# A change to a kernel

A Trainium2 kernel in raw Bass. Each change is traced through the code before it is run; then its result is given, and at the end why.

## The inputs

The reference program's inputs, by name, type and shape:

~~~text
x: float32 [4, 512, 512]
ctx_1024: float32 [4, 512, 256]
L0_attn_weight_qkv: float32 [768, 512]
L0_attn_weight_proj: float32 [512, 512]
L0_xattn_in_proj_w: float32 [512, 256]
L0_xattn_conv_w: float32 [512, 4]
L0_xattn_conv_b: float32 [512]
L0_xattn_x_proj_w: float32 [48, 512]
L0_xattn_dt_proj_w: float32 [512, 16]
L0_xattn_dt_proj_b: float32 [512]
L0_xattn_A_log: float32 [512, 16]
L0_xattn_D: float32 [512]
L0_ffn_lut: float32 [16]
L0_ffn_gate_idx: int32 [1376, 512]
L0_ffn_up_idx: int32 [1376, 512]
L0_ffn_down_idx: int32 [512, 1376]
~~~

## The kernel

This version passes the check below. Parts that the changes do not touch are left out, as marked.

~~~python
import concourse.bass as bass
from concourse import mybir
from contextlib import ExitStack
S, L, H = 4, 512, 512
QT, HD = 4, 32
DM, DI, DS, DR, TAPS = 256, 512, 16, 16, 4
P = 128
LQ = L // S
# ... lines 9 to 15 stand in the diff
FT = -(-F // P)
FLAST = F - (FT - 1) * P
EPS = 1e-5
MASKED = -1e30
def decoder_kernel(nc, xT, x, ctxT, wqkvT, wpT, ipT, chan, xpT, dtT, lut, idx, ident_c, headsum_c, spread_c,
# ... lines 21 to 23 left out
    x1_scratch = nc.dram_tensor("x1_scratch", [S, L, H], f32, kind="Internal").ap()
# ... lines 25 to 30 left out
    with top:
        def sem(name, ctx=top):
            return ctx.enter_context(nc.semaphore(name))
        ident = top.enter_context(nc.sbuf_tensor("ident", [P, P], f32))
        banks = top.enter_context(nc.psum_tensor("banks", [P, 8, 512], f32))
# ... lines 36 to 45 left out
def stage1(nc, top, ident, banks, ln, xT, x, ctxT, wqkvT, wpT, ipT, chan, xpT, dtT, ident_c, x1_scratch,
# ... lines 47 to 51 left out
    with ctx:
        def sb(name, shape, dt=f32):
            return ctx.enter_context(nc.sbuf_tensor(name, shape, dt))
        def sem(name):
            return ctx.enter_context(nc.semaphore(name))
        NH = 4 * QT
        wqkv = sb("wqkv", [P, HT, 6 * P])
        wp = sb("wp", [P, QT, H])
# ... lines 60 to 68 left out
        kv = sb("kv", [P, S, 2 * P])
        prod_a = sb("prod_a", [P, 4, H])
        prod_b = sb("prod_b", [P, 3, H])
        score = sb("score", [P, S, S, NH])
        prob = sb("prob", [P, S, S, NH])
        rowmax = sb("rowmax", [P, S, NH])
        rowsum = sb("rowsum", [P, S, NH])
        rowinv = sb("rowinv", [P, S, NH])
# ... lines 77 to 83 stand in the diff
        duT = sb("duT", [P, 2, S, DI])
        scaled = sb("scaled", [P, 2, S, DI])
        crep = sb("crep", [P, CR, L])
        decay = sb("decay", [P, DR_RING, L])
        state = sb("state", [P, GR, ET, L])
        b_rows, c_rows, dt_ones = bc_dt[0:DS, :], bc_dt[DS:2 * DS, :], bc_dt[2 * DS:3 * DS + 1, :]
        log_term = conv_in[:, :, TAPS - 1:]
        conv_w = lambda et, j: ch[:, et, j:j + 1]
# ... lines 92 to 105 stand in the diff
             "inv_ready prob_ready pv_step att_out attT_ready proj_out res_ready stat_ready mv_ready ve_ready "
             "rstd_ready mean_rstd_ready shift_ready x1_ready c_stored x1_out y_out").split()]
        added = [sem(f"added{r}") for r in range(GR)]
# ... lines 109 to 155 stand in the diff
            return added[g % GR], 16 * sum(i % DS != 1 for i in range(g % GR, g + 1, GR))
# ... lines 157 to 173 stand in the diff
                def load_ctx(m):
                    if m:
                        sp.wait_ge(inproj_out, ET * m)
                    sp.dma_start(ctx_sb[:], ctxT.rearrange("(t p) (b l) -> p t b l", p=P, b=S)[:, :, m, :])\
# ... lines 178 to 184 stand in the diff
                        sp.dma_start(xT_sb[:, t], source).then_inc(xT_in, 16)
                def load_x(c):
                    if c:
                        sp.wait_ge(x1_out, 16 * c)
                    sp.dma_start(x_sb[:], x.rearrange("s (c p) h -> p s c h", p=P)[:, :, c, :]).then_inc(x_in, 16)
                def store_c(m):
                    sp.wait_ge(bc_ready, m + 1)
# ... lines 192 to 200 left out
                def store_x1(c):
                    sp.wait_ge(x1_ready, S * c + S)
                    sp.dma_start(x1_scratch.rearrange("s (c p) h -> p s c h", p=P)[:, :, c, :], x_sb[:])\
                        .then_inc(x1_out, 16)
# ... lines 205 to 207 left out
                def store_first_odd(m):
                    sp.wait_ge(hc_ready, UN * m + 2 * ET)
                    sp.dma_start(y2_rows[:, m], group(DS * m + 1)).then_inc(odd_first, 16)
# ... lines 211 to 217 stand in the diff
                    repeat_c(g)
                store_skip(0)
                for b in range(S):
                    for n in range(DS):
# ... lines 222 to 238 stand in the diff
                        if n == 2:
                            store_first_odd(b)
                store_x1(S - 1)
# ... lines 242 to 244 left out
            def _(pe):
                mm = nc.tensor.matmul
                def in_proj(m, et, bank):
                    if et == 0:
                        pe.wait_ge(ctx_in, 16 * m + 16)
                    for t in range(DM // P):
                        last = mm(banks[:, bank, :], ip[:, t, et * P:(et + 1) * P], ctx_sb[:, t, :],
                                  start=t == 0, stop=t == DM // P - 1)
                    last.then_inc(inproj_out, 1)
                def convolve(m, et, bank):
# ... lines 255 to 258 left out
                    for j in range(TAPS):
                        last = mm(banks[:, bank, :], conv_diag[:, et, j, :], conv_in[:, et, j:j + L],
                                  start=j == 0, stop=j == TAPS - 1)
                    last.then_inc(conv_out, 1)
                def project_kv(c, s, bank):
# ... lines 264 to 266 left out
                    for t in range(HT):
                        last = mm(banks[:, bank, 0:2 * P], xT_sb[:, t, s, :], wqkv[:, t, QT * P:6 * P],
                                  start=t == 0, stop=t == HT - 1)
                    last.then_inc(kv_out, 1)
                def project_q(c, s, bank):
                    for t in range(HT):
                        last = mm(banks[:, bank, :], xT_sb[:, t, s, :], wqkv[:, t, 0:QT * P],
                                  start=t == 0, stop=t == HT - 1)
                    last.then_inc(q_out, 1)
                def x_proj(m, bank):
                    pe.wait_ge(w_in, 16 * N_W)
                    pe.wait_ge(u_ready, ET * m + ET)
                    for et in range(ET):
                        last = mm(banks[0:3 * DS, bank, :], xp_w[:, et, :], u[:, et, :],
                                  start=et == 0, stop=et == ET - 1)
                    last.then_inc(xproj_out, 1)
                def b_transposed(m, bank):
                    pe.wait_ge(bc_ready, m + 1)
                    for lc in range(S):
                        last = nc.tensor.transpose(banks[:, bank, lc * DS:(lc + 1) * DS],
# ... lines 287 to 292 left out
                def u_transposed(m, lc, bank):
                    pe.wait_ge(u_ready, ET * m + ET)
                    for et in range(ET):
                        last = nc.tensor.transpose(banks[:, bank, et * P:(et + 1) * P],
                                                   u[:, et, lc * LQ:(lc + 1) * LQ], ident[:])
                    last.then_inc(uT_out, 1)
                def delta_transposed(m, lc, bank):
                    pe.wait_ge(delta_ready, ET * m + ET)
                    for et in range(ET):
                        last = nc.tensor.transpose(banks[:, bank, et * P:(et + 1) * P],
                                                   delta[:, m % 2, et, lc * LQ:(lc + 1) * LQ], ident[:])
# ... lines 304 to 319 stand in the diff
                    if kind == "expneg":
                        return
                    if bank_freed(job):
                        pe.wait_ge(*bank_freed(job))
                    bank = bank_of(job)
                    if kind == "in":
                        in_proj(m, i, bank)
                    elif kind == "conv":
                        convolve(m, i, bank)
# ... lines 329 to 338 left out
                    elif kind == "uT":
                        u_transposed(m, i, bank)
                    elif kind == "dT":
                        delta_transposed(m, i, bank)
                    elif kind == "att":
                        attention_transposed(m, i, bank)
                    else:
                        project(m, i, bank)
                def input_transposed(k):
# ... lines 348 to 355 stand in the diff
                    last.then_inc(dbu_out, 1)
                pe.wait_ge(ip_in, 16)
                pe.wait_ge(ident_in, 16)
                for job in RAMP_JOBS:
                    do_job(job)
                for k in range(UNITS):
                    input_transposed(k)
                    for job in jobs_of(k // UN, k // ET % DS, k % ET):
                        do_job(job)
            @block.scalar
            def _(act):
# ... lines 367 to 378 stand in the diff
                    if et == 0 and m:
                        act.wait_ge(conv_out, ET * m)
                        act.wait_ge(delta_ready, ET * m)
                    act.wait_ge(inproj_out, ET * m + et + 1)
                    A(conv_in[:, et, TAPS - 1:], banks[:, bank_of(("in", m, et)), :], ACT.Copy).then_inc(xp_ready, 1)
                def silu_u(m):
                    if m:
                        act.wait_ge(y_init, 16 * m)
                    for et in range(ET):
                        act.wait_ge(conv_out, ET * m + et + 1)
                        A(u[:, et, :], banks[:, bank_of(("conv", m, et)), :], ACT.Silu, bias=conv_b(et))\
                            .then_inc(u_ready, 1)
                    nc.scalar.preload_act_table_set("natural_log_exp_and_others")
# ... lines 392 to 397 stand in the diff
                    if m:
                        act.wait_ge(c_stored, 16 * m)
                        act.wait_ge(bt_out, m)
                        act.wait_ge(dt_out, ET * m)
                    act.wait_ge(xproj_out, m + 1)
                    if m == 0:
                        act.wait_ge(setup_done, 4)
                    A(bc_dt[0:3 * DS, :], banks[0:3 * DS, bank_of(("xp", m, 0)), :], ACT.Copy).then_inc(bc_ready, 1)
                def keep_bt(m):
                    act.wait_ge(bt_out, m + 1)
                    A(BT[:, m % 2].rearrange("p c n -> p (c n)"), banks[:, bank_of(("bt", m, 0)), 0:S * DS], ACT.Copy)\
                        .then_inc(bt_ready, 1)
                def softplus_parts(m, pair):
                    for et in pair:
# ... lines 412 to 414 left out
                        A(log_term[:, et, :], banks[:, bank_of(("dt", m, et)), :], ACT.Abs).then_inc(abs_ready, 1)
                    for et in pair:
                        act.wait_ge(abs_ready, ET * m + et + 1)
                        if bank_freed(("expneg", m, et)):
                            act.wait_ge(*bank_freed(("expneg", m, et)))
                        A(banks[:, bank_of(("expneg", m, et)), :], log_term[:, et, :], ACT.Exp, scale=-1.0)\
                            .then_inc(expneg_ready, 1)
                    for et in pair:
                        act.wait_ge(expneg_ready, ET * m + et + 1)
# ... lines 424 to 434 stand in the diff
                    for et in range(ET):
                        A(u[:, et, :], u[:, et, :], ACT.Copy, scale=skip_d(et)).then_inc(skip_ready, 1)
                def exp_scores(c):
                    act.wait_ge(sub_ready, c + 1)
                    A(prob[:], prob[:], ACT.Exp, scale=float(HD) ** -0.5).then_inc(exp_ready, 1)
# ... lines 440 to 448 stand in the diff
                        A(x_sb[:, s, :], x_sb[:, s, :], ACT.Identity, bias=shift[:, s:s + 1], scale=rstd[:, s:s + 1])\
                            .then_inc(x1_ready, 1)
                def scale_input(g):
                    m, n = divmod(g, DS)
                    if n == 0:
                        act.wait_ge(duT_ready, S * m + S)
                        act.wait_ge(bt_ready, m + 1)
                    if g >= 2:
                        act.wait_ge(dbu_out, ET * (g - 2) + ET)
                    for lc in range(S):
                        A(scaled[:, g % 2, lc, :], duT[:, m % 2, lc, :], ACT.Copy, scale=BT[:, m % 2, lc, n:n + 1])\
                            .then_inc(scaled_ready, 1)
                def decays(g):
                    m, n = divmod(g, DS)
                    for et in range(ET):
                        k = ET * g + et
                        if n == 0:
                            act.wait_ge(delta_ready, ET * m + et + 1)
                        if k >= DR_RING:
                            act.wait_ge(scan_ready, k - DR_RING + 1)
                        A(decay[:, k % DR_RING, :], delta[:, m % 2, et, :], ACT.Exp, scale=negA[:, et, n:n + 1])\
                            .then_inc(decay_ready, 1)
# ... lines 471 to 543 stand in the diff
                def head_products(c, i):
                    buf = prod_a if i in (3, 1) else prod_b
                    if i == S - 1:
                        dve.wait_ge(kv_ready, S * c + S)
# ... lines 548 to 555 stand in the diff
                                    .to_broadcast(shape),
                                    kv[:, 0:i + 1, 0:P].unsqueeze(2).to_broadcast(shape), ALU.mult)\
# ... lines 558 to 570 stand in the diff
                    dve.wait_ge(exp_ready, c + 1)
                    V.tensor_reduce(rowsum[:], prob[:].rearrange("p i j h -> p i h j"), AX.X, ALU.add)\
                        .then_inc(sum_ready, 1)
                    dve.wait_ge(sum_ready, c + 1)
                    V.reciprocal(rowinv[:], rowsum[:]).then_inc(inv_ready, 1)
                def softplus(m, pair):
                    x = lambda et: banks[:, bank_of(("dt", m, et)), :]
                    t = lambda et: banks[:, bank_of(("expneg", m, et)), :]
                    full = lambda et: delta[:, m % 2, et, :]
                    for et in pair:
                        if et == 0 and m >= 2:
                            dve.wait_ge(decay_ready, UN * (m - 1))
                        dve.wait_ge(log_ready, ET * m + et + 1)
                        V.tensor_scalar(full(et), t(et), 1.0, -1.0, ALU.add, ALU.add).then_inc(rounded_ready, 1)
                    for et in pair:
                        dve.wait_ge(rounded_ready, ET * m + et + 1)
                        V.tensor_tensor(t(et), t(et), full(et), ALU.subtract).then_inc(rest_ready, 1)
                    for et in pair:
                        V.scalar_tensor_tensor(log_term[:, et, :], x(et), 0.0, log_term[:, et, :], ALU.max, ALU.add)\
                            .then_inc(base_ready, 1)
                    for et in pair:
                        dve.wait_ge(base_ready, ET * m + et + 1)
# ... lines 593 to 603 stand in the diff
                    if s == S - 1:
                        dve.wait_ge(x_in, 16 * c + 16)
                        if c:
                            dve.wait_ge(shift_ready, c)
                    V.tensor_tensor(x_sb[:, s, :], banks[:, bank_of(("proj", c, s)), :], x_sb[:, s, :], ALU.add)\
                        .then_inc(res_ready, 1)
                    dve.wait_ge(res_ready, S * c + nth(s) + 1)
                    V.bn_stats(stats[:, s, :], x_sb[:, s, :]).then_inc(stat_ready, 1)
                    dve.wait_ge(stat_ready, S * c + nth(s) + 1)
                    V.bn_aggr(meanvar[:, s, :], stats[:, s, :]).then_inc(mv_ready, 1)
                def scan(k):
# ... lines 615 to 617 left out
                    dve.wait_ge(dbu_out, k + 1)
                    dve.wait_ge(decay_ready, k + 1)
# ... lines 620 to 626 stand in the diff
                for et in range(ET):
                    for j in range(TAPS):
                        V.tensor_scalar(conv_diag[:, et, j, :], ident[:], conv_w(et, j), None, ALU.mult)\
                            .then_inc(diag_ready, 1)
# ... lines 631 to 654 stand in the diff
                    for n in range(DS):
# ... lines 656 to 675 stand in the diff
                                residual(b, res_at[at])
            @block.gpsimd
            def _(pool):
                G = nc.gpsimd
                def softmax_difference(c):
                    pool.wait_ge(max_ready, c + 1)
                    if c:
                        pool.wait_ge(pv_step, N_PV * c)
                    G.tensor_tensor(prob[:], score[:], rowmax[:].unsqueeze(2).to_broadcast([P, S, S, NH]),
# ... lines 685 to 689 left out
                def weighted_values(c, at):
                    i, j = PV[at]
                    buf = prod_a if i in (3, 1) else prod_b
                    if at == 0:
                        pool.wait_ge(prob_ready, c + 1)
                    if i < 2 and j == 0:
                        pool.wait_ge(att_out, S * c + nth(i + 2) + 1)
                    shape = [P, QT, 4, HD]
                    G.tensor_tensor(buf[:, j, :].rearrange("p (t g d) -> p t g d", t=QT, d=HD),
                                    prob[:, i, j, :].rearrange("p (t g) -> p t g", g=4).unsqueeze(3)
                                    .to_broadcast(shape),
                                    kv[:, j, P:2 * P].rearrange("p (g d) -> p g d", d=HD).unsqueeze(1)
                                    .to_broadcast(shape), ALU.mult).then_inc(pv_step, 1)
# ... lines 703 to 736 left out
                for b in range(S):
                    more = b + 1 < S
                    c = b + 1
                    for n in range(DS):
                        for et in range(ET):
                            at = (n, et)
                            k = UN * b + ET * n + et
# ... lines 744 to 766 stand in the diff
def stage234(nc, top, ident, banks, ln, lut, idx, x1_scratch, y_scratch, x2_scratch, wd_scratch, out):
    f32, f32r, i32 = mybir.dt.float32, mybir.dt.float32r, mybir.dt.int32
# ... lines 769 to 771 left out
    with ctx:
        def sb(name, shape, dt=f32):
            return ctx.enter_context(nc.sbuf_tensor(name, shape, dt))
        def sem(name):
            return ctx.enter_context(nc.semaphore(name))
        table = sb("table", [P, 16])
# ... lines 778 to 839 left out
        with nc.Block() as block:
# ... lines 841 to 893 left out
            def _(pe):
                mm = nc.tensor.matmul
                def residual(b):
                    pe.wait_ge(x1_in[b], 16)
                    for lt in range(4):
# ... lines 899 to 903 left out
                        for et in range(4):
                            last = mm(banks[:, 2 + lt, et * P:(et + 1) * P], yb[b][:, et, lt * P:(lt + 1) * P],
                                      ident[:], start=False, stop=et == 3)
                        last.then_inc(sum_out, 1)
                def x2_over(b):
                    pe.wait_ge(x2_ready, b * 4 + 4)
                    for ht in range(4):
                        if b:
                            pe.wait_ge(x2lo_ready, b * 4 + ht - (1 if b == 3 and ht >= 2 else 3))
                        for lt in range(4):
                            last = nc.tensor.transpose(banks[:, X2T_BANK(b, ht), lt * P:(lt + 1) * P],
                                                       x1b[b][:, lt, ht * P:(ht + 1) * P], ident[:])
                        last.then_inc(x2T_out, 1)
                def gate_up(f, par, blocks=range(TB), first=False):
                    pe.wait_ge(wlo_ready, f * 2 + 2)
                    for tb in blocks:
# ... lines 920 to 927 left out
                        for w in range(2):
                            for t in range(HT):
                                for n, (ws, xs) in enumerate(((0, 0), (0, 1), (1, 0))):
                                    last = mm(banks[:, 2 * tb + w, :], wgu[:, par, w, ws, t * P:(t + 1) * P],
# ... lines 932 to 944 left out
                def down(bank, f, hi, lo):
                    rows = P if f < FT - 1 else FLAST
                    for n, (h, w) in enumerate(((hi, wd[0]), (hi, wd[1]), (lo, wd[0]))):
                        last = mm(banks[:, bank, :], h[0:rows], w[0:rows, f, :],
# ... lines 949 to 951 left out
                for f in range(FT):
                    pe.wait_ge(wdlo_ready, f + 1)
                    pe.wait_ge(hglo_ready, f + 1)
                    for t in range(GT):
                        last = down(t, f, *[hg[f % 2][s][:, t * P:(t + 1) * P] for s in range(2)])
# ... lines 957 to 1232 left out
    wqkv = arr("L0_attn_weight_qkv").reshape(4, QT + 2, HD, H)
    wp = arr("L0_attn_weight_proj").reshape(H, 4, QT, HD)
# ... lines 1235 to 1237 left out
    xp = arr("L0_xattn_x_proj_w")
# ... lines 1239 to 1278 left out
~~~

## The check

Each version is built for the chip and then run in the instruction-level simulator with its race detector on. The run must end, and the outputs must be finite and agree with the reference within bounds. A version can fail by a data race, a semaphore race, a deadlock, NaN or inf, wrong values, a read of memory that it has not written, or a refusal by the build. The simulator fills memory that was never written with NaN and refuses most reads of bytes that still belong to an earlier tile.

## Change 1, to the kernel above

~~~diff
--- before.py
+++ after.py
@@ -9,7 +9,7 @@
 ET = DI // P
 HT = H // P
 CR = 4
-DR_RING = 4
+DR_RING = 8
 GR = 4
 NB = 4
 F = 1376
@@ -77,7 +77,6 @@
         attT = sb("attT", [P, S, QT, LQ])
         conv_in = sb("conv_in", [P, ET, TAPS - 1 + L])
         u = sb("u", [P, ET, L])
-        uT = sb("uT", [P, S, DI])
         delta = sb("delta", [P, 2, ET, L])
         bc_dt = sb("bc_dt", [4 * DS, L])
         BT = sb("BT", [P, 2, S, DS])
@@ -92,14 +91,14 @@
         conv_b = lambda et: ch[:, et, TAPS:TAPS + 1]
         skip_d = lambda et: ch[:, et, TAPS + 2:TAPS + 3]
         a_log = ch[:, :, TAPS + 3:TAPS + 3 + DS]
-        (ip_in, ch_in, ident_in, wqkv_in, w_in, ctx_in, xT_in, x_in, negA_ready, setup_done, diag_ready, half_ready,
+        (ip_in, ch_in, ident_in, wqkv_in, wp_in, w_in, ctx_in, xT_in, x_in, negA_ready, setup_done, mask_ready, diag_ready, half_ready,
          inproj_out, xp_ready, conv_out, u_ready, xproj_out, bc_ready, bt_out, bt_ready, dt_out, abs_ready, expneg_ready, log_ready,
          rounded_ready, rest_ready, base_ready, delta_ready, uT_out,
          uT_ready, deltaT_out, duT_ready, scaled_ready, decay_ready, dbu_out, scan_ready, hc_ready, skip_ready, y_init,
          odd_first, kv_out, kv_ready, q_out, prod_ready, score_ready, max_ready, sub_ready, exp_ready, sum_ready,
          inv_ready, prob_ready, pv_step, att_out, attT_ready, proj_out, res_ready, stat_ready, mv_ready, ve_ready,
          rstd_ready, mean_rstd_ready, shift_ready, x1_ready, c_stored, x1_out, y_out) = [sem(n) for n in (
-             "ip_in ch_in ident_in wqkv_in w_in ctx_in xT_in x_in negA_ready setup_done diag_ready half_ready "
+             "ip_in ch_in ident_in wqkv_in wp_in w_in ctx_in xT_in x_in negA_ready setup_done mask_ready diag_ready half_ready "
              "inproj_out xp_ready conv_out u_ready xproj_out bc_ready bt_out bt_ready dt_out abs_ready expneg_ready log_ready rounded_ready rest_ready base_ready delta_ready uT_out "
              "uT_ready deltaT_out duT_ready scaled_ready decay_ready dbu_out scan_ready hc_ready skip_ready y_init "
              "odd_first kv_out kv_ready q_out prod_ready score_ready max_ready sub_ready exp_ready sum_ready "
@@ -109,47 +108,52 @@
         crep_in = [sem(f"crep_in{r}") for r in range(CR)]
         UN = DS * ET
         UNITS = S * UN
-        N_W = 4
-        DOWN = (3, 2, 1, 0)
+        N_W = 3
+        DOWN = (3, 2, 1)
+        N_ROW = len(DOWN)
         nth = lambda s: S - 1 - s
         PV = [(i, j) for i in DOWN for j in range(i + 1)]
         N_PV = len(PV)
         pv_done = lambda i: sum(k + 1 for k in DOWN if k >= i)
         DT_JOBS = lambda m: [(kind, m, e + d) for e in (0, 2) for kind in ("dt", "expneg") for d in (0, 1)]
         RAMP_JOBS = ([("in", 0, et) for et in range(ET)] + [("conv", 0, et) for et in range(ET)]
-                     + [("kv", 0, s) for s in range(S)] + [("xp", 0, 0), ("q", 0, 3), ("bt", 0, 0)]
-                     + DT_JOBS(0) + [("q", 0, 2)]
-                     + [("uT", 0, lc) for lc in range(S)] + [("dT", 0, lc) for lc in range(S)]
-                     + [("q", 0, 1), ("q", 0, 0)])
-        EARLY_ATT = {(1, 0): 3, (1, 2): 2}
-        LATE_ATT = {(0, 1): 2, (2, 0): 1, (2, 2): 0}
-        JOBS_AT = {(0, 2): ("in", 0), (0, 3): ("in", 1), (1, 1): ("in", 2), (1, 3): ("in", 3),
-                   (2, 1): ("kv", 0), (2, 3): ("kv", 1), (3, 0): ("kv", 2), (3, 1): ("kv", 3),
-                   (3, 3): ("conv", 0), (4, 0): ("conv", 1), (4, 2): ("conv", 2), (5, 0): ("conv", 3),
-                   (5, 3): ("q", 3), (6, 1): ("xp", 0), (6, 3): ("q", 2),
-                   (7, 0): ("bt", 0), (7, 1): ("q", 1), (7, 2): ("q", 0), (8, 0): ("dt", 0), (8, 1): ("dt", 1), (9, 2): ("dt", 2), (9, 3): ("dt", 3),
-                   (10, 2): ("uT", 0), (10, 3): ("uT", 1), (11, 0): ("uT", 2), (11, 1): ("uT", 3),
-                   (11, 3): ("dT", 0), (12, 1): ("dT", 1), (12, 2): ("dT", 2), (12, 3): ("dT", 3),
-                   (15, 2): ("att", 3)}
-        PROJ_AT = {(12, 0): 3, (13, 0): 2, (13, 3): 1, (14, 2): 0}
-        LAST_PROJ_AT = {(3, 0): 3, (3, 2): 2, (4, 0): 1, (4, 2): 0}
+                     + [("kv", 0, 0), ("xp", 0, 0), ("kv", 0, 1), ("kv", 0, 2)] + DT_JOBS(0)
+                     + [("bt", 0, 0), ("kv", 0, 3)] + [("uT", 0, lc) for lc in range(S)] + [("q", 0, 3)]
+                     + [("dT", 0, lc) for lc in range(S)] + [("q", 0, 2), ("q", 0, 1)])
+        NEXT_AT = {(0, 0): ("in", 0), (0, 1): ("in", 1), (0, 2): ("in", 2), (0, 3): ("in", 3),
+                   (4, 2): ("kv", 0), (4, 3): ("kv", 1), (6, 0): ("kv", 2), (6, 1): ("kv", 3),
+                   (7, 1): ("uT", 2), (7, 2): ("uT", 3), (8, 0): ("dt", 0), (8, 1): ("dt", 1),
+                   (10, 0): ("dt", 2), (10, 1): ("dt", 3), (12, 0): ("q", 3), (12, 1): ("q", 2), (12, 2): ("q", 1),
+                   (12, 3): ("dT", 0), (13, 0): ("dT", 1), (13, 1): ("dT", 2), (13, 2): ("dT", 3)}
+        ALSO_AT = {(2, 2): ("conv", 0), (2, 3): ("conv", 1), (3, 0): ("conv", 2), (3, 1): ("conv", 3),
+                   (4, 1): ("xp", 0), (6, 1): ("bt", 0), (7, 0): ("uT", 0)}
+        THEN_AT = {(7, 0): ("uT", 1)}
+        ATT_ORDER = (3, 0, 2, 1)
+        ATT_AT = {(2, 0): 3, (2, 1): 0, (4, 1): 2, (6, 0): 1}
+        LAST_ATT_AT = {(2, 1): 3, (2, 2): 0, (3, 2): 2, (4, 3): 1}
+        att_nth = ATT_ORDER.index
+        PROJ_AT = {(14, 1): 3, (14, 2): 2, (14, 3): 1, (15, 0): 0}
+        LAST_PROJ_AT = {(5, 0): 3, (5, 2): 2, (6, 0): 1, (6, 2): 0}
         def jobs_of(b, n, et):
             out = []
-            if b == 0 and (n, et) in EARLY_ATT:
-                out.append(("att", 0, EARLY_ATT[n, et]))
-            if (n, et) in LATE_ATT and (b or n):
-                out.append(("att", b, LATE_ATT[n, et]))
-            if b + 1 < S and (n, et) in JOBS_AT:
-                kind, i = JOBS_AT[n, et]
-                out.append((kind, b + 1, i))
-                if kind == "dt" and i % 2:
-                    out += [("expneg", b + 1, i - 1), ("expneg", b + 1, i)]
+            att_at = ATT_AT if b + 1 < S else LAST_ATT_AT
+            if (n, et) in att_at:
+                out.append(("att", b, att_at[n, et]))
+            if b + 1 < S:
+                for table in (ALSO_AT, NEXT_AT, THEN_AT):
+                    if (n, et) in table:
+                        kind, i = table[n, et]
+                        out.append((kind, b + 1, i))
+                        if kind == "dt" and i % 2:
+                            out += [("expneg", b + 1, i - 1), ("expneg", b + 1, i)]
             proj_at = PROJ_AT if b + 1 < S else LAST_PROJ_AT
             if (n, et) in proj_at:
                 out.append(("proj", b, proj_at[n, et]))
             return out
         ORDERED = RAMP_JOBS + [job for b in range(S) for n in range(DS) for et in range(ET) for job in jobs_of(b, n, et)]
-        bank_of = lambda job: NB + ORDERED.index(job) % (8 - NB)
+        N_RAMP = len(RAMP_JOBS)
+        BANK = [at % 8 if at < N_RAMP else NB + at % (8 - NB) for at in range(len(ORDERED))]
+        bank_of = lambda job: BANK[ORDERED.index(job)]
         def group_sum(g):
             if g % DS == 1:
                 return odd_first, 16 * (g // DS) + 16
@@ -157,17 +161,20 @@
         y_rows = y_scratch.rearrange("b (p t) l -> p b (t l)", p=P)
         y2_rows = y2_scratch.rearrange("b (p t) l -> p b (t l)", p=P)
         group = lambda g: state[:, g % GR].rearrange("p t l -> p (t l)")
+        def freed(job):
+            kind, m, i = job
+            return {"in": (xp_ready, ET * m + i + 1), "conv": (u_ready, ET * m + i + 1),
+                    "kv": (kv_ready, S * m + i + 1), "q": (prod_ready, N_ROW * m + nth(i) + 1),
+                    "xp": (bc_ready, m + 1), "bt": (bt_ready, m + 1), "dt": (base_ready, ET * m + i + 1),
+                    "expneg": (delta_ready, ET * m + i + 1), "uT": (uT_ready, S * m + i + 1),
+                    "dT": (duT_ready, S * m + i + 1), "att": (attT_ready, S * m + att_nth(i) + 1),
+                    "proj": (res_ready, S * m + nth(i) + 1)}[kind]
         def bank_freed(job):
             at = ORDERED.index(job)
-            if at < 8 - NB:
-                return ()
-            kind, m, i = ORDERED[at - 8 + NB]
-            return {"in": (xp_ready, ET * m + i + 1), "conv": (u_ready, ET * m + i + 1),
-                    "kv": (kv_ready, S * m + i + 1), "q": (prod_ready, S * m + nth(i) + 1),
-                    "xp": (bc_ready, m + 1), "bt": (bt_ready, m + 1), "dt": (base_ready, ET * m + i + 1),
-                    "expneg": (delta_ready, ET * m + i + 1), "uT": (uT_ready, S * m + i + 1),
-                    "dT": (duT_ready, S * m + i + 1), "att": (attT_ready, S * m + nth(i) + 1),
-                    "proj": (res_ready, S * m + nth(i) + 1)}[kind]
+            before = [ORDERED[i] for i in range(at) if BANK[i] == BANK[at]]
+            return freed(before[-1]) if before else ()
+        def ramp_freed(bank):
+            return freed([ORDERED[i] for i in range(N_RAMP) if BANK[i] == bank][-1])
         with nc.Block() as block:
             @block.sync
             def _(sp):
@@ -178,7 +185,7 @@
                         .then_inc(ctx_in, 16)
                 def load_xT(c):
                     if c:
-                        sp.wait_ge(q_out, S * c)
+                        sp.wait_ge(q_out, N_ROW * c)
                         sp.wait_ge(kv_out, S * c)
                     for t in range(HT):
                         source = xT.rearrange("(t p) (s c l) -> t p s c l", p=P, s=S, c=S)[t, :, :, c, :]
@@ -211,7 +218,9 @@
                 sp.dma_start(ip[:], ipT.rearrange("(t p) n -> p t n", p=P)).then_inc(ip_in, 16)
                 load_ctx(0)
                 load_xT(0)
+                sp.dma_start(wqkv[:], wqkvT.rearrange("(t p) n -> p t n", p=P)).then_inc(wqkv_in, 16)
                 load_ctx(1)
+                sp.dma_start(wp[:], wpT.rearrange("(t p) n -> p t n", p=P)).then_inc(wp_in, 16)
                 load_x(0)
                 store_c(0)
                 for g in range(CR - 1):
@@ -222,17 +231,17 @@
                         g = DS * b + n + CR - 1
                         if n == 0 and b == 0:
                             load_xT(1)
-                        if n == 3 and b:
+                        if n == 2 and b:
                             store_x1(b - 1)
-                        if n == 3 and b + 2 < S:
+                        if n == 2 and b + 2 < S:
                             load_ctx(b + 2)
-                        if b + 1 < S and n == 5 and b or b + 1 == S and n == 4:
+                        if n == 4 and b:
                             load_x(b)
-                        if n == 7 and b + 1 < S:
+                        if n == 6 and b + 1 < S:
                             store_c(b + 1)
-                        if n == 12 and b + 2 < S:
+                        if n == 13 and b + 2 < S:
                             load_xT(b + 2)
-                        if n == 12 and b + 1 < S:
+                        if n == 13 and b + 1 < S:
                             store_skip(b + 1)
                         if g < DS * S:
                             repeat_c(g)
@@ -304,16 +313,23 @@
                     last.then_inc(deltaT_out, 1)
                 def attention_transposed(c, i, bank):
                     buf = prod_a if i in (3, 1) else prod_b
-                    pe.wait_ge(pv_step, N_PV * c + pv_done(i))
+                    if i:
+                        pe.wait_ge(pv_step, N_PV * c + pv_done(i))
+                    if i == 0:
+                        pe.wait_ge(kv_ready, S * c + S)
+                        mm(banks[:, bank, 0:LQ], kv[:, 0, P:2 * P], ident[:], start=True, stop=True).then_inc(att_out, 1)
+                        return
                     for t in range(QT):
                         for j in range(i + 1):
                             last = mm(banks[:, bank, t * LQ:(t + 1) * LQ], buf[:, j, t * P:(t + 1) * P], ident[:],
                                       start=j == 0, stop=j == i)
                     last.then_inc(att_out, 1)
                 def project(c, s, bank):
-                    pe.wait_ge(attT_ready, S * c + nth(s) + 1)
+                    if s == S - 1 and c == 0:
+                        pe.wait_ge(wp_in, 16)
+                    pe.wait_ge(attT_ready, S * c + att_nth(s) + 1)
                     for t in range(QT):
-                        last = mm(banks[:, bank, :], attT[:, s, t, :], wp[:, t, :], start=t == 0, stop=t == QT - 1)
+                        last = mm(banks[:, bank, :], attT[:, s, t if s else 0, :], wp[:, t, :], start=t == 0, stop=t == QT - 1)
                     last.then_inc(proj_out, 1)
                 def do_job(job):
                     kind, m, i = job
@@ -348,8 +364,7 @@
                     g, et = divmod(k, ET)
                     if et == 0:
                         pe.wait_ge(scaled_ready, S * g + S)
-                    if k >= NB:
-                        pe.wait_ge(scan_ready, k - NB + 1)
+                    pe.wait_ge(*((scan_ready, k - NB + 1) if k >= NB else ramp_freed(k)))
                     for lc in range(S):
                         last = nc.tensor.transpose(banks[:, k % NB, lc * LQ:(lc + 1) * LQ],
                                                    scaled[:, g % 2, lc, et * P:(et + 1) * P], ident[:])
@@ -367,12 +382,10 @@
                 A = nc.scalar.activation
                 act.dma_start(ch[:], chan).then_inc(ch_in, 16)
                 act.dma_start(ident[:], ident_c).then_inc(ident_in, 16)
-                act.dma_start(wqkv[:], wqkvT.rearrange("(t p) n -> p t n", p=P)).then_inc(wqkv_in, 16)
                 act.dma_start(xp_w[:], xpT.rearrange("(t p) n -> p t n", p=P)).then_inc(w_in, 16)
                 act.dma_start(dt_w[2 * DS:3 * DS, :], dtT).then_inc(w_in, 16)
                 act.dma_start(dt_w[3 * DS:3 * DS + 1, :].rearrange("o (t p) -> o t p", t=ET),
                               chan[:, :, TAPS + 1:TAPS + 2].rearrange("p t o -> o t p"), allow_slow_non_contiguous=True)                    .then_inc(w_in, 16)
-                act.dma_start(wp[:], wpT.rearrange("(t p) n -> p t n", p=P)).then_inc(w_in, 16)
                 act.wait_ge(ch_in, 16)
                 A(negA[:], a_log, ACT.Exp).then_inc(negA_ready, 1)
                 def keep_in(m, et):
@@ -392,6 +405,7 @@
                 def keep_kv(c, s):
                     if s == 0 and c:
                         act.wait_ge(pv_step, N_PV * c)
+                        act.wait_ge(att_out, S * (c - 1) + att_nth(0) + 1)
                     act.wait_ge(kv_out, S * c + s + 1)
                     A(kv[:, s, :], banks[:, bank_of(("kv", c, s)), 0:2 * P], ACT.Copy).then_inc(kv_ready, 1)
                 def keep_bc(m):
@@ -424,11 +438,11 @@
                         A(log_term[:, et, :], banks[:, bank_of(("expneg", m, et)), :], ACT.Ln, bias=1.0)\
                             .then_inc(log_ready, 1)
                 def keep_uT(m):
-                    if m:
-                        act.wait_ge(duT_ready, S * m)
+                    if m >= 2:
+                        act.wait_ge(scaled_ready, S * DS * (m - 1))
                     for lc in range(S):
                         act.wait_ge(uT_out, S * m + lc + 1)
-                        A(uT[:, lc, :], banks[:, bank_of(("uT", m, lc)), :], ACT.Copy).then_inc(uT_ready, 1)
+                        A(duT[:, m % 2, lc, :], banks[:, bank_of(("uT", m, lc)), :], ACT.Copy).then_inc(uT_ready, 1)
                 def skip_term(m):
                     act.wait_ge(xproj_out, m + 1)
                     act.wait_ge(uT_out, S * m + S)
@@ -440,9 +454,12 @@
                 def keep_attT(c, s):
                     if s == S - 1 and c:
                         act.wait_ge(proj_out, S * c)
-                    act.wait_ge(att_out, S * c + nth(s) + 1)
-                    A(attT[:, s].rearrange("p t l -> p (t l)"), banks[:, bank_of(("att", c, s)), :], ACT.Copy)\
-                        .then_inc(attT_ready, 1)
+                    act.wait_ge(att_out, S * c + att_nth(s) + 1)
+                    if s:
+                        A(attT[:, s].rearrange("p t l -> p (t l)"), banks[:, bank_of(("att", c, s)), :], ACT.Copy)\
+                            .then_inc(attT_ready, 1)
+                    else:
+                        A(attT[:, 0, 0, :], banks[:, bank_of(("att", c, s)), 0:LQ], ACT.Copy).then_inc(attT_ready, 1)
                 def normalized(c):
                     act.wait_ge(shift_ready, c + 1)
                     for s in range(S):
@@ -471,73 +488,64 @@
                 for et in range(ET):
                     keep_in(0, et)
                 silu_u(0)
-                for s in range(S):
-                    keep_kv(0, s)
+                keep_kv(0, 0)
                 keep_bc(0)
-                keep_bt(0)
+                keep_kv(0, 1)
+                keep_kv(0, 2)
                 softplus_parts(0, (0, 1))
                 softplus_parts(0, (2, 3))
+                keep_bt(0)
+                keep_kv(0, 3)
                 keep_uT(0)
                 scale_input(0)
                 decays(0)
+                scale_input(1)
+                decays(1)
                 exp_scores(0)
                 skip_term(0)
                 for b in range(S):
                     more = b + 1 < S
                     m = c = b + 1
                     for n in range(DS):
-                        g = DS * b + n + 1
-                        if n == 1 and more:
-                            keep_in(m, 1)
-                        elif n == 2:
-                            if b == 0:
-                                keep_attT(0, 3)
-                                keep_attT(0, 2)
-                            if more:
-                                keep_in(m, 3)
-                        elif n == 3:
-                            keep_attT(b, 0)
-                            if more:
-                                keep_kv(c, 1)
+                        g = DS * b + n + 2
                         if g < DS * S:
                             scale_input(g)
                             decays(g)
-                        if n == 0 and b:
+                        if n == 1:
+                            keep_attT(b, 3)
+                            keep_attT(b, 0)
+                        elif n == (4 if more else 2):
                             keep_attT(b, 2)
-                        if n == 1 and b:
-                            normalized(b - 1)
-                        if n == 2:
+                        elif n == (5 if more else 3):
                             keep_attT(b, 1)
                         if n == 8 and not more:
                             normalized(b)
                         if more:
                             if n == 0:
-                                keep_in(m, 0)
-                            elif n == 1:
-                                keep_in(m, 2)
+                                for et in range(ET):
+                                    keep_in(m, et)
                             elif n == 2:
+                                silu_u(m)
+                            elif n == 4:
+                                keep_bc(m)
                                 keep_kv(c, 0)
-                            elif n == 3:
+                                keep_kv(c, 1)
+                            elif n == 5:
                                 keep_kv(c, 2)
                                 keep_kv(c, 3)
-                            elif n == 5:
-                                silu_u(m)
+                                keep_bt(m)
                             elif n == 6:
-                                keep_bc(m)
+                                keep_uT(m)
                             elif n == 7:
-                                keep_bt(m)
-                            elif n == 8:
                                 softplus_parts(m, (0, 1))
                             elif n == 9:
                                 softplus_parts(m, (2, 3))
                             elif n == 10:
-                                keep_uT(m)
-                            elif n == 11:
                                 skip_term(m)
-                            elif n == 12:
+                            elif n == 13:
                                 exp_scores(c)
                             elif n == 15:
-                                keep_attT(c, 3)
+                                normalized(b)
             @block.vector
             def _(dve):
                 V = nc.vector
@@ -548,8 +556,8 @@
                         if c:
                             dve.wait_ge(att_out, S * c)
                     if i < 2:
-                        dve.wait_ge(score_ready, S * c + nth(i + 2) + 1)
-                    dve.wait_ge(q_out, S * c + nth(i) + 1)
+                        dve.wait_ge(score_ready, N_ROW * c + nth(i + 2) + 1)
+                    dve.wait_ge(q_out, N_ROW * c + nth(i) + 1)
                     shape = [P, i + 1, QT, P]
                     V.tensor_tensor(buf[:, 0:i + 1, :].rearrange("p j (t d) -> p j t d", d=P),
                                     banks[:, bank_of(("q", c, i)), :].rearrange("p (t d) -> p t d", d=P).unsqueeze(1)
@@ -558,13 +566,13 @@
                         .then_inc(prod_ready, 1)
                 def head_sums(c, i):
                     buf = prod_a if i in (3, 1) else prod_b
-                    dve.wait_ge(prod_ready, S * c + nth(i) + 1)
+                    dve.wait_ge(prod_ready, N_ROW * c + nth(i) + 1)
                     if i == S - 1 and c:
                         dve.wait_ge(sub_ready, c)
                     V.tensor_reduce(score[:, i, 0:i + 1, :], buf[:, 0:i + 1, :].rearrange("p j (h d) -> p j h d", d=HD),
                                     AX.X, ALU.add).then_inc(score_ready, 1)
                 def row_maximum(c):
-                    dve.wait_ge(score_ready, S * c + S)
+                    dve.wait_ge(score_ready, N_ROW * c + N_ROW)
                     V.tensor_reduce(rowmax[:], score[:].rearrange("p i j h -> p i h j"), AX.X, ALU.max)\
                         .then_inc(max_ready, 1)
                 def row_inverse(c):
@@ -593,11 +601,10 @@
                         dve.wait_ge(rest_ready, ET * m + et + 1)
                         V.tensor_tensor(full(et), t(et), log_term[:, et, :], ALU.add).then_inc(delta_ready, 1)
                 def du_product(m, lc):
-                    if lc == 0 and m >= 2:
-                        dve.wait_ge(scaled_ready, S * DS * (m - 1))
                     dve.wait_ge(uT_ready, S * m + lc + 1)
                     dve.wait_ge(deltaT_out, S * m + lc + 1)
-                    V.tensor_tensor(duT[:, m % 2, lc, :], banks[:, bank_of(("dT", m, lc)), :], uT[:, lc, :], ALU.mult)\
+                    V.tensor_tensor(duT[:, m % 2, lc, :], banks[:, bank_of(("dT", m, lc)), :], duT[:, m % 2, lc, :],
+                                    ALU.mult)\
                         .then_inc(duT_ready, 1)
                 def residual(c, s):
                     dve.wait_ge(proj_out, S * c + nth(s) + 1)
@@ -620,7 +627,9 @@
                     V.tensor_tensor_scan(state[:, g % GR, et, :], decay[:, k % DR_RING, :], banks[:, k % NB, :], 0.0,
                                          ALU.mult, ALU.add).then_inc(scan_ready, 1)
                 V.memset(conv_in[:, :, 0:TAPS - 1], 0.0).then_inc(setup_done, 1)
-                V.memset(score[:], MASKED).then_inc(setup_done, 1)
+                V.memset(score[:], MASKED).then_inc(mask_ready, 1)
+                dve.wait_ge(mask_ready, 1)
+                V.memset(score[:, 0, 0, :], 0.0).then_inc(setup_done, 1)
                 V.memset(bc_dt[2 * DS:4 * DS, :], 1.0).then_inc(setup_done, 1)
                 dve.wait_ge(ch_in, 16)
                 dve.wait_ge(ident_in, 16)
@@ -631,24 +640,22 @@
                 dve.wait_ge(negA_ready, 1)
                 V.tensor_scalar(negA[:], negA[:], -1.0, None, ALU.mult).then_inc(setup_done, 1)
                 dve.wait_ge(setup_done, 4)
+                softplus(0, (0, 1))
+                softplus(0, (2, 3))
                 head_products(0, 3)
                 head_sums(0, 3)
-                softplus(0, (0, 1))
-                softplus(0, (2, 3))
+                for lc in range(S):
+                    du_product(0, lc)
                 head_products(0, 2)
                 head_sums(0, 2)
-                for lc in range(S):
-                    du_product(0, lc)
                 head_products(0, 1)
                 head_sums(0, 1)
-                head_products(0, 0)
-                head_sums(0, 0)
                 row_maximum(0)
-                QK_AT = {(6, 2): 3, (7, 1): 2, (7, 3): 1, (8, 2): 0}
-                SUMS_AT = {(7, 0): 3, (7, 2): 2, (8, 1): 1, (8, 3): 0}
-                DU_AT = {(12, 0): 0, (12, 2): 1, (13, 0): 2, (13, 1): 3}
-                RES_AT = {(12, 1): 3, (13, 2): 2, (14, 1): 1, (15, 0): 0}
-                LAST_RES_AT = {(3, 3): 3, (4, 1): 2, (4, 3): 1, (5, 1): 0}
+                QK_AT = {(11, 2): 3, (11, 3): 2, (12, 1): 1}
+                SUMS_AT = {(11, 3): 3, (12, 0): 2, (12, 2): 1}
+                DU_AT = {(12, 3): 0, (13, 0): 1, (13, 1): 2, (13, 2): 3}
+                RES_AT = {(13, 3): 3, (14, 0): 2, (14, 1): 1, (14, 3): 0}
+                LAST_RES_AT = {(5, 1): 3, (5, 3): 2, (6, 1): 1, (6, 3): 0}
                 for b in range(S):
                     more = b + 1 < S
                     m = c = b + 1
@@ -656,20 +663,20 @@
                         for et in range(ET):
                             at = (n, et)
                             scan(UN * b + ET * n + et)
-                            if b == 0 and at == (0, 0):
+                            if b == 0 and at == (0, 1):
                                 row_inverse(0)
                             if more:
                                 if at in QK_AT:
                                     head_products(c, QK_AT[at])
                                 if at in SUMS_AT:
                                     head_sums(c, SUMS_AT[at])
-                                if at in ((9, 1), (10, 1)):
+                                if at in ((9, 0), (11, 0)):
                                     softplus(m, (0, 1) if n == 9 else (2, 3))
                                 if at in DU_AT:
                                     du_product(m, DU_AT[at])
-                                if at == (9, 3):
+                                if at == (12, 3):
                                     row_maximum(c)
-                                if at == (13, 3):
+                                if at == (14, 2):
                                     row_inverse(c)
                             res_at = RES_AT if more else LAST_RES_AT
                             if at in res_at:
@@ -744,23 +751,21 @@
                             output_product(k)
                             if et == 1 and k >= ET:
                                 add_group(k // ET - 1)
-                            if k == 0:
+                            if k == 2:
                                 softmax_quotient(0)
-                            if b == 0 and k and 2 * k - 2 < N_PV:
-                                weighted_values(0, 2 * k - 2)
-                                weighted_values(0, 2 * k - 1)
-                            if b and at in ((0, 2), (0, 3)):
-                                weighted_values(b, 6 + et)
+                            w = k - 3 if b == 0 else k - UN * b
+                            if 0 <= w < 7:
+                                weighted_values(b, w)
+                            if at in ((2, 3), (3, 0)):
+                                weighted_values(b, 7 + n - 2)
                             if b and at == (4, 0):
                                 add_odd_sum(b - 1)
                             if more:
-                                if at == (10, 3):
+                                if at == (12, 3):
                                     softmax_difference(c)
-                                elif at == (13, 3):
+                                elif at == (14, 2):
                                     softmax_quotient(c)
-                                if n >= 14:
-                                    weighted_values(c, ET * (n - 14) + et)
-                            if at == ((15, 3) if more else (6, 0)):
+                            if at == ((15, 0) if more else (7, 0)):
                                 norm_factors(b)
                 add_group(DS * S - 1)
                 add_odd_sum(S - 1)
~~~

### Trace

1. Hunks, in order.
   - `DR_RING` 4→8; SBUF `uT` removed; semaphores `wp_in`, `mask_ready` added.
   - `N_W` 3; `DOWN` loses row 0; new job tables, `ATT_ORDER`, and `BANK` (8 banks in the ramp, then 4..7).
   - `freed`, `bank_freed` and `ramp_freed` rewritten.
   - SP: `wqkv`/`wp` loads move here, and trigger steps shift.
   - PE: row 0 attention from `kv`; `project` waits `wp_in`; `input_transposed` waits `ramp_freed`.
   - ACT: extra `att_out` wait in `keep_kv`; `keep_uT` writes `duT`; row 0 `keep_attT` is short; inputs and decays run two groups ahead.
   - DVE: `N_ROW` counts, in-place `du_product`, row 0 score memset, new positions.
   - Pool: new positions for softmax and weighted values.

2. Space. `decay` grows by 4·512·4 = 8192 bytes per partition; `uT` [P,4,512] fp32 frees 4·512·4 = 8192. The net is zero. Two more semaphores are small against the 256 on the core, of which some are reserved.

3. Loads. `w_in` now has xp_w, dt_w and the dt_w bias row: 48 = 16·`N_W`. `wp` has its own `wp_in`, waited before the first project (c=0, s=3, first in `PROJ_AT`); later projects follow on PE. `wqkv_in` still gets 16, from the SP queue, and nothing before that DMA on SP waits for compute.

4. Row 0 arithmetic. Is `score` row 0 written? The whole tile gets `MASKED`, `mask_ready` is waited, then `score[:, 0, 0, :]` gets 0. `setup_done` still totals 4 (conv_in, score row 0, bc_dt, negA). Row 0 has max 0, exp 1 for j=0 and 0 elsewhere, so the weight is exactly 1. Attention output for every t is then V itself: `kv[:, 0, P:2 * P]` transposed by `ident` gives [128,128], kept in `attT[:, 0, 0, :]`, and `t if s else 0` reuses it for each t. The unwritten `attT[:,0,1..3]` is never read.

5. Counts. PV has 4+3+2 = 9 entries; `pv_done` is 4, 7, 9. Pool issues w=0..6 and then 7 at (2,3), 8 at (3,0): nine. For (1,0), the wait is `att_out` S·c+1, the first increment of `ATT_ORDER` (3,0,2,1), which is row 3, so `prod_a` is free. `attT_ready` uses `att_nth` in the ACT order 3,0,2,1. Does V survive until row 0 is transposed? `keep_kv` waits S·(c-1)+2, which covers att 0. Counts for q, prod and score are 3 per chunk, at nth 0,1,2.

6. Ramp banks. There are 33 jobs. in 0–3; conv 4–7; kv0 0, xp 1, kv1 2, kv2 3; dt0 4, dt1 5, expneg0/1 6/7; dt2 0, dt3 1, expneg2/3 2/3; bt 4, kv3 5; uT 6,7,0,1; q3 2; dT 3,4,5,6; q2 7; q1 0. `bank_freed` takes the last earlier job in that bank: dt2 waits kv_ready 1, bt waits base_ready 1, uT0 delta_ready 1, q3 delta_ready 3, dT1 bt_ready 1, dT2 kv_ready 4, q1 uT_ready 3. ACT keeps kv0, bc, kv1, kv2 before the softplus parts, so expneg2/3 find kv_ready 2 and 3 met.
   DVE runs softplus first, then head product 3 (kv_ready 4, q3), du (dT0..3), then q2, q1. PE issues in that same order, so no cycle.

7. Ramp to steady. `input_transposed(0..3)` waits: bank 0 q1 prod_ready 3; bank 1 uT3 uT_ready 4; bank 2 q3 prod_ready 1; bank 3 dT0 duT_ready 1. All come before scan 0. First in-jobs are positions 33..36, banks 5,6,7,4; their predecessors dT2, dT3, q2, dT1 are found by the search over `BANK`. From 37 on, the predecessor is four jobs back. No two engines meet in one bank.

8. In-place `duT`. Does ACT overwrite `duT[m%2]` too early? `keep_uT` waits `scaled_ready` S·DS·(m-1) for m≥2, all reads of block m-2; ACT at n=6 has already issued them, so the wait clears. `du_product` waits `uT_ready` and reads and writes the same elements. `scale_input` waits duT_ready S·m+S. Only ACT's copy and DVE's product touch it in between, each ordered.

9. Two groups ahead. `scale_input(g)` waits dbu_out for g-2, which fits the two slots. `decays(g)` reuses slot k-8 after scan_ready k-7. Groups 0 and 1 need neither. Inside block b, ACT n does group n+2.
   - n=0: needs PE through (0,3), the in jobs; these free on res_ready of the previous block (done by (14,3)).
   - n=1: att 3 and 0 at (2,0),(2,1) need scaled group 2 (done) and pv 4 (pool k=6 in b=0).
   - n=2: PE through (2,3); silu needs conv3 at (3,1), whose bank waits att 0, kept at n=1.
   - n=4: att2, xp, kv0, kv1 use conv banks, freed by silu. keep_kv0 needs pv 9 at pool (3,0).
   - n=5: att1 waits att2's bank; kv2 waits xp; bt and kv3 wait kv0, kv1; all kept at n=4.
   - n=6, 7, 9: uT, dt0/1, dt2/3; dt2 needs base_ready from DVE (9,0), whose decay 9 was issued at n=7; log for (11,0) comes at n=9 after decay 11.

10. DVE waits ahead of PE. Head product 3 at (11,2) waits q3 at PE (12,0), which needs scan (11,0) and scaled 12 (ACT n=10): met. Product 2 at (11,3) needs scan (11,1); product 1 at (12,1) needs scan (11,2). du0 at (12,3) uses dT0 in PE (12,3), whose bank was expneg3's. Residual 3 at (13,3) waits proj 3 at PE (14,1): scan (13,1) and scaled 14 (ACT n=12, which needs dbu of group 12 and scans of group 12) are met. Residuals at (14,0), (14,1), (14,3) need proj at (14,2), (14,3), (15,0), requiring scans (13,2), (13,3), (14,0). All are earlier on DVE.
   `row_inverse` at (14,2) needs exp at ACT n=13, fed by pool's difference at (12,3) after row_maximum at (12,3). Closed.

11. Last block and tail. att at (2,1),(2,2),(3,2),(4,3) are kept at ACT n=1,1,2,3; PE (4,3) needs scaled 4, done at n=2, and scan (3,3). proj at (5,0),(5,2),(6,0),(6,2) precede residuals at (5,1),(5,3),(6,1),(6,3). Factors at (7,0), normalized at n=8.

12. SP. `load_x(b)` at n=4 follows `store_x1(b-1)` at n=2; x1_ready comes from ACT n=15 of the previous block, factors from pool (15,0). `load_ctx(b+2)` at n=2 waits inproj_out, done at (0,3). `store_c(b+1)` at n=6 follows keep_bc at n=4. `load_xT(b+2)` at n=13 waits q_out 3·(b+2), q1 at (12,2); `store_skip` waits ACT n=10. No SP wait points to work that needs a later SP transfer.

13. Left-out lines (convolution waits, skip waits, state ring) are not judged; the printed increments they could use keep their order.

14. Weighing. No fault was found. The riskiest new access is PE's direct read of `kv` for row 0, closed by `act.wait_ge(att_out, S * (c - 1) + att_nth(0) + 1)`; next is the shared `duT`, closed by `act.wait_ge(scaled_ready, S * DS * (m - 1))`. The forecast is a pass, with the residual risk in an ordering cycle among the many moved positions.

Verdict before the run: it passes the check (chance of passing: 82 in 100).

### Result

The version passed the check. It also gave the right result on a Trainium2 chip.

## Why change 1 passed

A near version deadlocked:

~~~text
DeadlockException: Deadlock detected!
simulate(): machine quiescent with 16 timeline(s) still parked — deadlock:
  core 0 I-2620: parked on SemWait { wait: SyncWait { sync_type: semaphore, id: 136, ant_name: Some("dbu_out"), wait_mode: sem_ge_imm, wait_value: Some(16), wait_reg: None }, receive_overhead_ns: 8 }
  core 0 I-3825: parked on SemWait { wait: SyncWait { sync_type: semaphore, id: 136, ant_name: Some("dbu_out"), wait_mode: sem_ge_imm, wait_value: Some(15), wait_reg: None }, receive_overhead_ns: 11 }
[cut]
~~~

From that version to this one (the hunks that bear on the fault; 8 others are left out):

~~~diff
--- before.py
+++ after.py
@@ -122,23 +122,29 @@
                      + [("dT", 0, lc) for lc in range(S)] + [("q", 0, 2), ("q", 0, 1)])
         NEXT_AT = {(0, 0): ("in", 0), (0, 1): ("in", 1), (0, 2): ("in", 2), (0, 3): ("in", 3),
-                   (2, 0): ("conv", 0), (2, 2): ("conv", 1), (3, 1): ("conv", 2), (3, 2): ("conv", 3),
-                   (4, 1): ("kv", 0), (4, 3): ("kv", 1), (5, 0): ("kv", 2), (5, 2): ("kv", 3),
-                   (6, 0): ("xp", 0), (6, 2): ("q", 3), (7, 1): ("bt", 0), (7, 2): ("dt", 0), (7, 3): ("dt", 1),
-                   (8, 0): ("q", 2), (8, 2): ("q", 1),
-                   (9, 0): ("uT", 0), (9, 1): ("uT", 1), (9, 2): ("uT", 2), (9, 3): ("uT", 3),
-                   (10, 2): ("dt", 2), (10, 3): ("dt", 3),
-                   (13, 1): ("dT", 0), (13, 2): ("dT", 1), (13, 3): ("dT", 2), (14, 0): ("dT", 3)}
-        ATT_AT = {(2, 1): 3, (3, 0): 2, (4, 0): 1, (4, 2): 0}
-        PROJ_AT = {(11, 0): 3, (11, 2): 2, (12, 0): 1, (12, 2): 0}
-        LAST_PROJ_AT = {(4, 3): 3, (5, 1): 2, (5, 3): 1, (6, 1): 0}
+                   (4, 2): ("kv", 0), (4, 3): ("kv", 1), (6, 0): ("kv", 2), (6, 1): ("kv", 3),
+                   (7, 1): ("uT", 2), (7, 2): ("uT", 3), (8, 0): ("dt", 0), (8, 1): ("dt", 1),
+                   (10, 0): ("dt", 2), (10, 1): ("dt", 3), (12, 0): ("q", 3), (12, 1): ("q", 2), (12, 2): ("q", 1),
+                   (12, 3): ("dT", 0), (13, 0): ("dT", 1), (13, 1): ("dT", 2), (13, 2): ("dT", 3)}
+        ALSO_AT = {(2, 2): ("conv", 0), (2, 3): ("conv", 1), (3, 0): ("conv", 2), (3, 1): ("conv", 3),
+                   (4, 1): ("xp", 0), (6, 1): ("bt", 0), (7, 0): ("uT", 0)}
+        THEN_AT = {(7, 0): ("uT", 1)}
+        ATT_ORDER = (3, 0, 2, 1)
+        ATT_AT = {(2, 0): 3, (2, 1): 0, (4, 1): 2, (6, 0): 1}
+        LAST_ATT_AT = {(2, 1): 3, (2, 2): 0, (3, 2): 2, (4, 3): 1}
+        att_nth = ATT_ORDER.index
+        PROJ_AT = {(14, 1): 3, (14, 2): 2, (14, 3): 1, (15, 0): 0}
+        LAST_PROJ_AT = {(5, 0): 3, (5, 2): 2, (6, 0): 1, (6, 2): 0}
         def jobs_of(b, n, et):
             out = []
-            if b + 1 < S and (n, et) in NEXT_AT:
-                kind, i = NEXT_AT[n, et]
-                out.append((kind, b + 1, i))
-                if kind == "dt" and i % 2:
-                    out += [("expneg", b + 1, i - 1), ("expneg", b + 1, i)]
-            if (n, et) in ATT_AT:
-                out.append(("att", b, ATT_AT[n, et]))
+            att_at = ATT_AT if b + 1 < S else LAST_ATT_AT
+            if (n, et) in att_at:
+                out.append(("att", b, att_at[n, et]))
+            if b + 1 < S:
+                for table in (ALSO_AT, NEXT_AT, THEN_AT):
+                    if (n, et) in table:
+                        kind, i = table[n, et]
+                        out.append((kind, b + 1, i))
+                        if kind == "dt" and i % 2:
+                            out += [("expneg", b + 1, i - 1), ("expneg", b + 1, i)]
             proj_at = PROJ_AT if b + 1 < S else LAST_PROJ_AT
             if (n, et) in proj_at:
@@ -507,10 +514,9 @@
                         if n == 1:
                             keep_attT(b, 3)
-                        elif n == 2:
+                            keep_attT(b, 0)
+                        elif n == (4 if more else 2):
                             keep_attT(b, 2)
-                        elif n == 3:
+                        elif n == (5 if more else 3):
                             keep_attT(b, 1)
-                        elif n == 4:
-                            keep_attT(b, 0)
                         if n == 8 and not more:
                             normalized(b)
@@ -519,24 +525,24 @@
                                 for et in range(ET):
                                     keep_in(m, et)
-                            elif n == 3:
+                            elif n == 2:
                                 silu_u(m)
                             elif n == 4:
+                                keep_bc(m)
                                 keep_kv(c, 0)
                                 keep_kv(c, 1)
                             elif n == 5:
-                                keep_bc(m)
                                 keep_kv(c, 2)
                                 keep_kv(c, 3)
+                                keep_bt(m)
+                            elif n == 6:
+                                keep_uT(m)
                             elif n == 7:
-                                keep_bt(m)
                                 softplus_parts(m, (0, 1))
                             elif n == 9:
-                                keep_uT(m)
+                                softplus_parts(m, (2, 3))
                             elif n == 10:
-                                softplus_parts(m, (2, 3))
-                            elif n == 11:
+                                skip_term(m)
+                            elif n == 13:
                                 exp_scores(c)
-                            elif n == 12:
-                                skip_term(m)
                             elif n == 15:
                                 normalized(b)
~~~

The riskiest place is ACT running two groups ahead while PE reuses four banks. At step n, ACT first runs `scale_input(g)` with `g = DS * b + n + 2`. That call waits for the transposes of group g - 2, so a job that PE reaches before those are done must not need something ACT does later.

The rule is in the code: `bank_freed` makes a steady job, past the first four, wait for the job four earlier in `ORDERED`.

In the near version that order runs conv 0, att 3, conv 1, att 2, conv 2. So conv 2 at (3, 1) waits for conv 0's bank, `u_ready` 5 in the first block. There `silu_u(m)` stands at n == 3, behind `scale_input(5)`, which needs `dbu_out` 16. PE has issued the transposes only up to k = 13, so `dbu_out` stands at 14.

The message fits. The wait for 16 is likely `scale_input(5)`, and the wait for 15 likely scan(14) on DVE. The message names no engine, and PE's own wait is cut.

In the passing version att 3 and att 0 come before the convs. Conv 2 and conv 3 then wait for attT copies that ACT makes at n == 1. `silu_u(m)` stands at n == 2, where `scale_input(4)` needs only `dbu_out` 12, so conv 3 at (3, 1) can be waited for. Either half of the repair alone is not run.

The trace in hindsight. The forecast was right. Step 9 came nearest with "conv3 at (3,1), whose bank waits att 0, kept at n=1". The relation that the near version lacks is the same one for conv 2, which step 9 does not name: here conv 2 waits for att 3, there it waits for conv 0, while conv 3 there already waits for att 3.

The recount agrees on 33 ramp jobs, first in-jobs in banks 5, 6, 7, 4, nine value products, and 8192 bytes gained against 8192 freed.

The result settles the doubt left in step 14, a cycle among the moved positions, and the left-out convolution, skip and state-ring waits of step 13, for this build and run. Step 6's "no cycle" also leaned on ramp code whose convolution waits are not printed.

To carry over. When job tables and an engine's lookahead move together, find for each job the earlier job whose bank it reuses. Then check that the engine freeing that bank does so before any wait that needs a later transpose from PE.
